# A change to a kernel

A Trainium2 kernel in raw Bass for eight cores. Each change is traced through the code before it is run; then its result is given, and at the end why.

## The inputs

From the reference program:

~~~python
kernel_name = 'mk_seq_postln_d2_jaxref_r8_5c4605'
~~~

The reference program's inputs, by name, type and shape, before any split over the cores:

~~~text
L0_attn_x: float32 [4, 1024, 128]
L0_attn_in_proj_w: float32 [4, 384, 128]
L0_attn_in_proj_b: float32 [4, 384]
L0_attn_out_proj_w: float32 [4, 128, 128]
L0_attn_out_proj_b: float32 [4, 128]
L0_attn_ffn1_w: float32 [4, 512, 128]
L0_attn_ffn1_b: float32 [4, 512]
L0_attn_ffn2_w: float32 [4, 128, 512]
L0_attn_ffn2_b: float32 [4, 128]
L0_attn_ln1_w: float32 [4, 128]
L0_attn_ln1_b: float32 [4, 128]
L0_attn_ln2_w: float32 [4, 128]
L0_attn_ln2_b: float32 [4, 128]
L0_attn_final_w: float32 [128]
L0_attn_final_b: float32 [128]
L0_ffn_w1_w: float32 [512, 128]
L0_ffn_w1_s: float32 [512]
L0_ffn_w2_w: float32 [512, 128]
L0_ffn_w2_s: float32 [512]
L0_ffn_h1_w: float32 [512, 512]
L0_ffn_h1_s: float32 [512]
L0_ffn_h2_w: float32 [512, 512]
L0_ffn_h2_s: float32 [512]
L0_ffn_w3_w: float32 [128, 512]
L0_ffn_w3_s: float32 [128]
L1_attn_Wq: float32 [128, 128]
L1_attn_bq: float32 [128]
L1_attn_Wk: float32 [128, 128]
L1_attn_bk: float32 [128]
L1_attn_Wv: float32 [128, 128]
L1_attn_bv: float32 [128]
L1_attn_Wp: float32 [128, 128]
L1_attn_bp: float32 [128]
L1_attn_lambda_q1: float32 [8, 1, 8]
L1_attn_lambda_k1: float32 [8, 1, 8]
L1_attn_lambda_q2: float32 [8, 1, 8]
L1_attn_lambda_k2: float32 [8, 1, 8]
L1_ffn_switch_w: float32 [128, 8]
L1_ffn_switch_b: float32 [8]
L1_ffn_w1: float32 [8, 128, 512]
L1_ffn_b1: float32 [8, 512]
L1_ffn_w2: float32 [8, 512, 128]
L1_ffn_b2: float32 [8, 128]
~~~

## The kernel

This version passes the check below. Parts that the changes do not touch are left out, as marked.

~~~python
import concourse.bass as bass
from concourse import mybir
from contextlib import ExitStack
import numpy as np
F32 = mybir.dt.float32
BF16 = mybir.dt.bfloat16
ALU = mybir.AluOpType
ACT = mybir.ActivationFunctionType
AX = mybir.AxisListType
CORES = 8
P = 128
B, T, D = 4, 1024, 128
LAYERS = 4
HEADS, HD = 16, 8
PAIRS = HEADS // 2
TEAM = 4
TEAMS = HEADS // TEAM
FF = 512
FT = FF // P
EXPERTS = 8
QT = T // P
HALF = T // 2
HT = HALF // P
EPS = 1e-5
SCALE = HD ** -0.5
LAMBDA_INIT = 0.8
BLOCK_TILES = ((0, 4), (4, 2), (6, 2))
NBLK = len(BLOCK_TILES)
HROWS = 64
Q_PARTS = (0, 0, 0, 1, 2, 1)
K_PARTS = (1, 2, 0, 0, 0, 1)
PART_BLOCKS = len(Q_PARTS)
PART_ROWS = PART_BLOCKS * HD
MAX_ROW = PART_ROWS + 6
EXTRA_ROWS = HROWS - PART_ROWS
ROW_BLOCKS = HROWS // HD
MASKED = -1e30
LOWEST = -3e38
LN1_W, LN1_B, LN2_W, LN2_B, BQ, BK, B1 = 0, 1, 2, 3, 4, 5, 6
N_COLS = B1 + FT
BV, BO, B2 = 0, 1, 2
# ... lines 42 to 58 stand in the diff
HIDDEN_STEPS = 1
GELU_STEPS = 2
FFN2_STEPS = 2
FFN2_ADD = 1.5
PROJ_ADD = 0.75
SPLIT_STEPS = 3.5
WRITE_STEPS = 4
NORM2 = 5
NORM4 = 6
NORM_STEP = 0.33
EARLY_FROM = 1
EARLY = 3
def token_cols(t):
    return slice((t % 4) * P, (t % 4 + 1) * P)
def tokens(b_):
    return b_.rearrange("p (t d) -> p t d", d=P)
# ... lines 75 to 81 stand in the diff
        self.first_diag = tile0 if causal else QT
        self.t0, self.st0, self.pv0 = t0, st0, pv0
# ... lines 84 to 93 stand in the diff
        self.ticks = len(self.st) // 2
        self.end = t0 + self.ticks - 1
        order = [j for j, _, _ in self.groups]
        self.last_group = [max(order.index(j) for _, _, j, _, _ in b) for b in self.st]
        self.at = {(h, j): (i, col) for i, b in enumerate(self.st) for col, h, j, _, _ in b}
        self.banks = []
        by_half = []
        for half in range(2):
            banks = []
            scores = [(r, h, kb, min(HALF, n - kb * HALF), causal and n - kb * HALF <= HALF)
                      for r in range(nt) for h in range(half, TEAM, 2)
                      for n in [(tile0 + r + 1) * P if causal else T] for kb in range((n + HALF - 1) // HALF)]
            for score in sorted(scores, key=lambda a: -a[3]):
                for b in banks:
                    col = b[-1][0] + b[-1][1][3]
                    if col + score[3] <= HALF:
                        b.append((col, score))
                        break
                else:
# ... lines 113 to 121 stand in the diff
        return slice(HROWS * (h % 2), HROWS * (h % 2 + 1))
    def first_col(self, j):
        return max(0, (j - self.first_diag) * P) if self.causal else 0
    def group_tick(self, i):
        _, after, more = self.groups[i]
        return self.t0 + (after + 1) // 2 - 1 + more
# ... lines 128 to 135 stand in the diff
class Plan:
    def __init__(self, units, pauses=()):
        self.units, self.total = units, units[-1].end + 1
        self.first, self.last = units[0].bank_ticks[0], units[-1].end + OUT_LAG + 1
        self.unit_at = {u.t0 + c: (u, c) for u in units for c in range(u.ticks)}
        ring = {g: [] for g in range(self.first, self.last + 1)}
        self.split_at, self.groups_at = {}, {}
        for u in units:
            for i in range(len(u.banks)):
                ring[u.bank_ticks[i]].append(("score", u, i))
        for u in units:
            ring[u.found + MAX_DELAY].append(("max", u, 0))
            ring[u.end + OUT_LAG].append(("out", u, 0))
            self.split_at.setdefault(u.found + 1, []).append(u)
            for i in range(len(u.groups)):
                self.groups_at.setdefault(u.group_tick(i) + PV_LAG, []).append((u, i))
        for g in pauses:
            to = g + EARLY_FROM
            for later in range(to + 1, min(to + EARLY, self.last) + 1):
                ring[to] += [a for a in ring.get(later, ()) if a[0] == "score"]
                if later in ring:
                    ring[later] = [a for a in ring[later] if a[0] != "score"]
        self.ring, self.place = {}, {}
        n = 0
        for g in range(self.first, self.last + 1):
            self.ring[g] = []
            for what, u, i in sorted(ring[g], key=lambda a: ("score", "max", "out").index(a[0])):
                self.ring[g].append((what, u, i, n))
                self.place[what, u.index, i] = n
                n += 1
class Side:
    def __init__(self, before, blk, ffn, project, final, start, pace=1.0):
        self.blk, (self.tile0, self.nt) = blk, BLOCK_TILES[blk]
        self.W = self.nt * P
        self.ffn, self.project, self.final = ffn, project, final
        self.first = project == 0 and blk == 0
        self.tiles = slice(self.tile0, self.tile0 + self.nt)
        self.cols = slice(self.tile0 * P, (self.tile0 + self.nt) * P)
        self.base = dict(before)
        norm = NORM2 if self.nt == 2 else NORM4
        self.moments_tick = NORM_STEP * self.nt
        steps = []
        if ffn is not None:
            steps += [("turn", 1, 1), ("proj", 1, PROJ_STEPS), ("norm", 0, norm), ("turn_norm", 1, TURN_STEPS)]
            steps += [(("hidden", f), 1, HIDDEN_STEPS) for f in range(FT)] + [("gelu", 0, GELU_STEPS), ("ffn2", 1, FFN2_STEPS)]
        if final:
            steps += [("norm2", 0, norm), ("sum", 0, 3), ("norm3", 0, norm)]
        if project is not None:
            steps += [("norm2", 0, norm), ("turn2", 1, TURN_STEPS), ("q", 1, 1), ("k", 1, 1), ("v", 1, 1),
                      ("split", 0, SPLIT_STEPS), ("write", 0, WRITE_STEPS)]
        self.step, item, tick = {}, before["items"], start
        for name, items, ticks in steps:
            self.step[name] = (int(np.ceil(tick)), item)
            item += items
            tick += ticks * pace
        self.norm_ticks, self.end = norm, tick
        norms = (ffn is not None) + (project is not None) + 2 * bool(final)
        made = {"items": item - before["items"], "norms": norms, "tiles": norms * self.nt, "ffn": int(ffn is not None),
                "projects": int(project is not None), "finals": int(final)}
        self.after = {k: before[k] + made[k] for k in before}
    NOTHING = {"items": 0, "norms": 0, "tiles": 0, "ffn": 0, "projects": 0, "finals": 0}
def build(nc, x_in, own_in, layer_wi, layer_wo, layer_f1, layer_f2, layer_cols, layer_rows,
# ... lines 198 to 201 left out
    with ctx:
# ... lines 203 to 210 left out
        minus_one = sb("minus_one", [P, 4, TEAM])
# ... lines 212 to 253 left out
        q_bufs = [sb(f"q_buf{i}", [P, PAIRS, nt * P], BF16) for i, (_, nt) in enumerate(BLOCK_TILES)]
# ... lines 255 to 265 left out
        all_parts = [sb(f"parts{i}", [P, 2, nt, TEAM, t0 + nt]) for i, (t0, nt) in enumerate(BLOCK_TILES)]
        neg_max = sb("neg_max", [P, 2, 4, TEAM])
        max_bf = sb("max_bf", [P, 2, 8 * TEAM], BF16)
        maxT = sb("maxT", [8 * TEAM, 2, P], BF16)
        o_sum = sb("o_sum", [P, 2, 4, TEAM, HD + 1])
        o_rec = sb("o_rec", [P, 2, 4, TEAM])
# ... lines 272 to 277 left out
        psum = ctx.enter_context(nc.psum_tensor("psum", [P, 8 * 512], F32))
# ... lines 279 to 282 left out
        def signals(stage, names):
            return {n: ctx.enter_context(nc.semaphore(f"{stage}_{n}")) for n in names.split()}
# ... lines 285 to 290 left out
        SC, SD = signals("causal", ATT + LOADED), signals("differential", ATT)
# ... lines 292 to 295 left out
        ST = signals("tern", "turned xnT gate up silu hidden h1 g1 h2 g2 w3 scaled sum" + LN)
        SM = signals("moe", "turned xnT bias_loaded loaded0 loaded1 loaded2 logits step gate hidden gelu y tmp acc stored lexp" + LN)
        def norm_begin(v, s, src, tiles, norms=0, at=0):
            for t in range(tiles):
                nc.vector.bn_stats(stats[:, at + t, :], src[:, t, :]).then_inc(s["stats"], 1)
            norm_moments(v, s, tiles, norms, at)
        def norm_moments(v, s, tiles, norms, at):
            v.wait_ge(s["stats"], tiles * (norms + 1))
            for t in range(tiles):
                nc.vector.bn_aggr(mv[:, at + t, :], stats[:, at + t, :]).then_inc(s["moments"], 1)
            v.wait_ge(s["moments"], tiles * (norms + 1))
            nc.vector.tensor_scalar(var_eps[:, at:at + tiles], mv[:, at:at + tiles, 1], EPS, None, ALU.add)\
                .then_inc(s["var"], 1)
        def norm_end(v, s, src, dst, tiles, norms=0, at=0):
            v.wait_ge(s["rstd"], norms + 1)
            for t in range(tiles):
                nc.vector.tensor_scalar(dst[:, t, :], src[:, t, :], mv[:, at + t, 0:1], rstd[:, at + t:at + t + 1],
# ... lines 313 to 316 left out
        def layer_norm_pool(g, s, tiles, norms=0, at=0):
            g.wait_ge(s["var"], norms + 1)
            nc.gpsimd.tensor_tensor(rstd[:, at:at + tiles], var_eps[:, at:at + tiles], neg_half[:, at:at + tiles], ALU.pow)\
# ... lines 320 to 323 left out
        def write_part(e, kind, part, src, cols, dst, order, signal):
            n = cols.stop - cols.start
            blocks = [i for i in range(len(order)) if order[i] == part]
            step = blocks[1] - blocks[0] if len(blocks) > 1 else 1
            e.dma_start(dst[kind, blocks[0]:blocks[-1] + 1:step, :, :, :, cols].rearrange("b d a h t -> (d a h) b t"),
                        src[:, part, 0:n].unsqueeze(1).broadcast_to([P, len(blocks), n])).then_inc(signal, 16)
# ... lines 330 to 370 left out
        def side_sync(a, sp):
# ... lines 372 to 376 left out
            if a.project is not None:
                l = a.project
                if l > 0:
                    yield a.step["v"][0]
                    for half in range(2):
                        sp.wait_ge(SC[f"q_loaded{a.blk}{half}"], 32 * l)
                        sp.wait_ge(SC[f"k_loaded{a.blk}{half}"], 32 * l)
                for part in range(3):
                    yield (a.step["v"][0] + 1, a.step["split"][0] + 2, a.step["write"][0])[part]
                    sp.wait_ge(s[("part1", "part2", "part3")[part]], 2 * b["projects"] + 2)
                    write_part(sp, 0, part, q_part, a.cols, q_rows, Q_PARTS, s["written"])
                    write_part(sp, 0, part, k_part, a.cols, k_rows, K_PARTS, s["written"])
# ... lines 389 to 393 left out
                if l > 0:
                    sp.wait_ge(SC["exp_done"], st_after[l - 1, a.blk])
                for half in range(2):
                    load_queries(sp, 0, q_bufs[a.blk], a.cols, half, SC[f"q_loaded{a.blk}{half}"])
                    load_keys(sp, 0, l % 2, a.cols, half, SC[f"k_loaded{a.blk}{half}"])
        def side_tensor(a, pe):
# ... lines 400 to 408 left out
            if a.ffn is not None:
# ... lines 410 to 412 left out
                pe.wait_ge(SC["normed"], units_after[l, a.blk])
# ... lines 414 to 439 left out
            if a.project is not None:
# ... lines 441 to 450 left out
                for o, name in enumerate("qk"):
# ... lines 452 to 461 left out
        def side_scalar(a, e):
# ... lines 463 to 480 left out
            if a.project is not None:
# ... lines 482 to 494 left out
                for full, part in ((q32, q_part), (k32, k_part)):
                    nc.scalar.activation(part[:, 0, 0:a.W], full[:, 0:a.W], ACT.Identity).then_inc(s["part1"], 1)
                for i, (full, part) in enumerate(((q32, q_part), (k32, k_part))):
                    yield a.step["split"][0] + 1 + i
                    e.wait_ge(s["rest"], 2 * b["projects"] + i + 1)
                    nc.scalar.activation(part[:, 1, 0:a.W], full[:, 0:a.W], ACT.Identity).then_inc(s["part2"], 1)
# ... lines 501 to 506 left out
        def side_gpsimd(a, g):
# ... lines 508 to 528 left out
            if a.project is not None:
                yield from side_norm_pool(a, g, which, "norm2")
                if not a.first:
                    yield from side_split(a, g, nc.gpsimd)
        def side_split(a, e, engine):
            s, b = SS, a.base
            for i, (full, part) in enumerate(((q32, q_part), (k32, k_part))):
                yield a.step["split"][0] + 0.5 * i
                e.wait_ge(s["part1"], 2 * b["projects"] + i + 1)
                engine.tensor_tensor(full[:, 0:a.W], full[:, 0:a.W], part[:, 0, 0:a.W],
                                     ALU.subtract).then_inc(s["rest"], 1)
            for i, (full, part) in enumerate(((q32, q_part), (k32, k_part))):
                yield a.step["split"][0] + 2 + 0.5 * i
                e.wait_ge(s["part2"], 2 * b["projects"] + i + 1)
                engine.tensor_tensor(part[:, 2, 0:a.W], full[:, 0:a.W], part[:, 1, 0:a.W],
# ... lines 544 to 561 left out
        def side_vector(a, v):
# ... lines 563 to 590 left out
            if a.project is not None:
                l = a.project
                if l == 0:
                    yield a.step["norm2"][0]
                    v.wait_ge(S0["x0" if a.blk == 0 else "x1"], 16)
# ... lines 596 to 614 left out
                if a.first:
                    yield from side_split(a, v, nc.vector)
        def beside(sides, part, engine):
            def all_parts():
                for a in sides:
                    yield from part(a, engine)
# ... lines 621 to 630 left out
        def attention(s, units, sides, kind):
            pauses = [a.step["gelu"][0] for a in sides if a.ffn is not None]
            plan = Plan(units, pauses)
            causal_kind = kind == 0
            queries_of = q_bufs if causal_kind else diff_bufs
            group_of = [u.pv0 + i for u in units for i in u.last_group]
            parts_of = all_parts if causal_kind else [all_parts[-1]] * 2
            ticks = range(plan.first, plan.last + 1)
# ... lines 639 to 642 left out
            def seen(b_, u, i):
                return b_[:, 0:u.st[i][-1][0] + u.st[i][-1][4]]
            with nc.Block() as block:
                @block.sync
                def _(sp):
# ... lines 648 to 652 left out
                    for g in ticks:
# ... lines 654 to 657 left out
                        for what, u, i, n in plan.ring[g]:
                            if what == "max":
                                sp.wait_ge(s["ring_free"], n + 1)
                                for h in range(2):
                                    r = HROWS * h + MAX_ROW
                                    sp.dma_start(queries_of[u.blk][r:r + 2, 2 * u.team:2 * u.team + 2, :],
                                                 maxT[4 * u.nt * h:4 * u.nt * (h + 1), u.index % 2, :])\
                                        .then_inc(s[f"max_rows{u.index % 2}"], 16)
                    run_side(float("inf"))
                    for par in range(2):
                        sp.wait_ge(s[f"max_rows{par}"], 32 * (len(units) // 2))
                @block.gpsimd
                def _(g):
                    run_side = beside(sides, side_gpsimd, g)
                    def split_max(u):
                        g.wait_ge(s["max_found"], u.index + 1)
                        if u.index >= 2:
                            g.wait_ge(s["ring_full"], plan.place["max", u.index - 2, 0] + 1)
                        nm = neg_max[:, u.index % 2, 0:u.nt].rearrange("p t (a h) -> p h a t", h=2)
                        halves = max_bf[:, u.index % 2, 0:8 * u.nt].rearrange("p (h l a t) -> p h l a t", h=2, l=2, a=2)
                        nc.gpsimd.tensor_copy(halves[:, :, 0], nm).then_inc(s["max_step"], 1)
                        g.wait_ge(s["max_step"], u.index + 1)
                        nc.gpsimd.tensor_tensor(halves[:, :, 1], nm, halves[:, :, 0],
                                                ALU.subtract).then_inc(s["max_ready"], 1)
                    def normalise(u, n):
                        p, nt, tile0 = u.index % 2, u.nt, u.tile0
                        g.wait_ge(s["ring_free"], n + 1)
                        if u is not units[-1]:
                            nc.gpsimd.tensor_tensor(o_rec[:, p, 0:nt], o_sum[:, p, 0:nt, :, HD], minus_one[:, 0:nt, :],
                                                    ALU.pow).then_inc(s["o_step"], 1)
                            g.wait_ge(s["o_step"], u.index + 1)
                        else:
                            g.wait_ge(s["o_last"], 1)
                        nc.gpsimd.tensor_tensor(
                            attn[:, tile0:tile0 + nt, TEAM * HD * u.team:TEAM * HD * (u.team + 1)]
                            .rearrange("p t (h d) -> p t h d", h=TEAM),
                            o_sum[:, p, 0:nt, :, 0:HD],
                            o_rec[:, p, 0:nt].unsqueeze(3).broadcast_to([P, nt, TEAM, HD]), ALU.mult)\
                            .then_inc(s["normed"], 1)
                    if causal_kind:
                        nc.gpsimd.memset(neg_half[:], -0.5).then_inc(S0["memset"], 1)
                        g.wait_ge(S0["memset"], 1)
                        run_side(plan.first - 1)
                        set_up_pool(g)
                        g.wait_ge(S0["memset"], MEMSETS)
                    for tick in ticks:
                        run_side(tick)
                        for u in plan.split_at.get(tick, ()):
                            split_max(u)
                        for what, u, i, n in plan.ring.get(tick - 1, ()):
                            if what == "out":
                                normalise(u, n)
                    for what, u, i, n in plan.ring[plan.last]:
                        if what == "out":
                            normalise(u, n)
                    run_side(float("inf"))
                @block.tensor
                def _(pe):
                    run_side = beside(sides, side_tensor, pe)
                    def ring(n):
                        if n >= RING:
                            pe.wait_ge(s["ring_free"], n - RING + 1)
                        return ring_bank(n)
                    def open_scores(u, i, n):
                        if i == 0 and u.team % (TEAMS // 2) == 0:
                            half = u.team // (TEAMS // 2)
                            if causal_kind:
                                pe.wait_ge(s[f"q_loaded{u.blk}{half}"], 32 * (u.layer + 1))
                                for b in range(u.blk + 1):
                                    pe.wait_ge(s[f"k_loaded{b}{half}"], 32 * (u.layer + 1))
                            else:
                                pe.wait_ge(SPROJ[f"q_loaded{u.blk}{half}"], 32)
                                pe.wait_ge(SPROJ[f"k_loaded{half}"], 64)
                        ring(n)
                    def score(u, i, n, step):
                        at, part = divmod(step, 3)
                        col, (r, head, kb, m, diagonal) = u.banks[i][at]
                        half, pair, rows = *u.place(head), u.rows(head)
                        if part == 0:
                            mm = nc.tensor.matmul(ring_bank(n)[:, col:col + m], queries_of[u.blk][rows, pair, r * P:(r + 1) * P],
                                                  k_buf[rows, u.layer % 2, pair, kb * HALF:kb * HALF + m],
                                                  start=True, stop=not diagonal)
                        elif diagonal:
                            first = col + m - P + (part - 1) * HROWS
                            mm = nc.tensor.matmul(ring_bank(n)[:, first:first + HROWS], later[rows, 0, part - 1, :],
                                                  eye[rows, :], start=False, stop=part == 2)
                        if step == 3 * len(u.banks[i]) - 1 - 2 * (not diagonal):
                            mm.then_inc(s["ring_full"], 1)
                    def open_turned(u, i, n):
                        if i == 0:
                            pe.wait_ge(s[f"max_rows{u.index % 2}"], 32 * (u.index // 2 + 1))
                        if n >= ST_RING:
                            pe.wait_ge(s["exp_done"], n - ST_RING + 1)
                    def turned_scores(u, i, n, step):
                        at, part = divmod(step, 3)
                        col, head, j, c0, w = u.st[i][at]
                        half, pair, rows = *u.place(head), u.rows(head)
                        diagonal = j >= u.first_diag
                        if part == 0:
                            mm = nc.tensor.matmul(st_bank(n)[:, col:col + w], k_buf[rows, u.layer % 2, pair, j * P:(j + 1) * P],
                                                  queries_of[u.blk][rows, pair, c0:u.W], start=True, stop=not diagonal)
                        elif diagonal:
                            first = col + (part - 1) * HROWS
                            mm = nc.tensor.matmul(st_bank(n)[:, first:first + HROWS], later[rows, 1, part - 1, :],
                                                  eye[rows, :], start=False, stop=part == 2)
                        if step == 3 * len(u.st[i]) - 1 - 2 * (not diagonal):
                            mm.then_inc(s["st_full"], 1)
                    def fill(banks):
                        for what, u, i, n in banks:
                            if what == "score":
                                open_scores(u, i, n)
                            else:
                                open_turned(u, i, n)
                        for step in range(3 * max(len((u.banks if what == "score" else u.st)[i]) for what, u, i, n in banks)):
                            for what, u, i, n in banks:
                                if what == "score" and step < 3 * len(u.banks[i]):
                                    score(u, i, n, step)
                                elif what == "turned" and step < 3 * len(u.st[i]):
                                    turned_scores(u, i, n, step)
                    def values(u, g):
                        j, after, _ = u.groups[g]
                        pe.wait_ge(s["exp_done"], u.st0 + after)
                        if g == 0:
                            if u.index > 0:
                                pe.wait_ge(s["o_evac"], u.index)
                            if causal_kind and u.team == 0:
                                pe.wait_ge(SS["free"], values_ready[u.layer, u.blk])
                        c0 = u.first_col(j)
                        for h in range(TEAM):
                            i, col = u.at[h, j]
                            mm = nc.tensor.matmul(bank(PV_BANK)[32 * h:32 * h + HD + 1, c0:u.W],
                                                  v_augs[u.layer % 2][:, j, TEAM * u.team + h, :],
                                                  probs[:, (u.st0 + i) % PROBS, col:col + u.W - c0],
                                                  start=g == 0, stop=g == len(u.groups) - 1, skip_group_check=True)
                        mm.then_inc(s["pv_done"], 1)
                    def turn_max(u, n):
                        dst = ring(n)
                        pe.wait_ge(s["max_ready"], u.index + 1)
                        nc.tensor.transpose(dst[0:8 * u.nt, 0:P // 2].bitcast(BF16), max_bf[:, u.index % 2, 0:8 * u.nt],
                                            identb[:, :]).then_inc(s["ring_full"], 1)
                    def turn_out(u, n):
                        dst = ring(n)
                        pe.wait_ge(s["o_evac"], u.index + 1)
                        for t in range(u.nt):
                            mm = nc.tensor.transpose(dst[:, token_cols(t)], o_sb[:, u.index % 2, token_cols(t)], ident[:, :])
                        mm.then_inc(s["ring_full"], 1)
                    if causal_kind:
                        run_side(plan.first - 1)
                        pe.wait_ge(S0["memset"], MEMSETS)
                        for t in range(4):
                            nc.tensor.matmul(bank(PV_BANK)[:, token_cols(t)], zeros[:, :], zeros[:, :],
                                             start=True, stop=True)
                    for g in ticks:
                        items = plan.ring[g]
                        banks = [a for a in items if a[0] == "score"]
                        u_, c = plan.unit_at.get(g, (None, 0))
                        if u_:
                            banks += [("turned", u_, i, u_.st0 + i) for i in (2 * c, 2 * c + 1)]
                        for at in range(0, len(banks), 2):
                            fill(banks[at:at + 2])
                        for what, u, i, n in items:
                            if what == "max":
                                turn_max(u, n)
                        for u, i in plan.groups_at.get(g, ()):
                            values(u, i)
                        for what, u, i, n in items:
                            if what == "out":
                                turn_out(u, n)
                        run_side(g)
                    run_side(float("inf"))
                @block.scalar
                def _(a):
                    run_side = beside(sides, side_scalar, a)
                    def evacuate(u):
                        a.wait_ge(s["pv_done"], u.pv0 + len(u.groups))
                        if u.index >= 2:
                            a.wait_ge(s["ring_full"], plan.place["out", u.index - 2, 0] + 1)
                        nc.scalar.activation(o_sb[:, u.index % 2, 0:u.W], bank(PV_BANK)[:, 0:u.W], ACT.Identity)\
                            .then_inc(s["o_evac"], 1)
                    ended = {u.end + EVAC_LAG: u for u in units}
                    if causal_kind:
                        a.wait_ge(S0["memset"], 1)
                        nc.scalar.activation(lam_exp[:, 0, :], neg_half[:, 0:HEADS // 2], ACT.Exp)
                        run_side(plan.first - 1)
                    for g in ticks:
# ... lines 843 to 846 left out
                        for i in (2 * c, 2 * c + 1) if u else ():
                            n = u.st0 + i
# ... lines 849 to 855 left out
                def _(v):
                    run_side = beside(sides, side_vector, v)
                    def row_max(u, i, n):
                        v.wait_ge(s["ring_full"], n + 1)
                        parts = parts_of[u.blk][:, u.index % 2]
                        scores = u.banks[i]
                        col, (r, h, kb, m, _) = scores[0]
# ... lines 863 to 867 left out
                        else:
                            for col, (r, h, kb, m, _) in scores:
# ... lines 870 to 874 left out
                        if i == len(u.banks) - 1:
                            v.wait_ge(s["ring_free"], n + 1)
                            if u.index >= 2:
                                v.wait_ge(s["max_ready"], u.index - 1)
                            nc.vector.tensor_reduce(neg_max[:, u.index % 2, 0:u.nt, :],
                                                    parts, op=ALU.max,
                                                    axis=AX.X, negate=True).then_inc(s["max_found"], 1)
                    def copy_max(u, n):
                        v.wait_ge(s["ring_full"], n + 1)
                        if u.index >= 2:
                            v.wait_ge(s[f"max_rows{u.index % 2}"], 32 * (u.index // 2))
                        nc.vector.tensor_copy(maxT[0:8 * u.nt, u.index % 2, :],
                                              ring_bank(n)[0:8 * u.nt, 0:P // 2].bitcast(BF16)).then_inc(s["ring_free"], 1)
                    def copy_out(u, n):
                        v.wait_ge(s["ring_full"], n + 1)
                        if u.index >= 2:
                            v.wait_ge(s["normed"], u.index - 1)
                        src = ring_bank(n)[:, 0:u.W].rearrange("p (t h c) -> p t h c", t=u.nt, h=TEAM)
                        nc.vector.tensor_copy(o_sum[:, u.index % 2, 0:u.nt], src[:, :, :, 0:HD + 1])\
                            .then_inc(s["ring_free"], 1)
                        if u is units[-1]:
                            v.wait_ge(s["ring_free"], n + 1)
                            nc.vector.reciprocal(o_rec[:, u.index % 2, 0:u.nt], o_sum[:, u.index % 2, 0:u.nt, :, HD])\
                                .then_inc(s["o_last"], 1)
                    if causal_kind:
# ... lines 900 to 902 left out
                        run_side(plan.first - 1)
                        v.wait_ge(S0["low"], NBLK)
                    for g in ticks:
                        run_side(g)
                        for at, (what, u, i, n) in enumerate(plan.ring[g]):
                            run_side(g + at / len(plan.ring[g]))
                            if what == "score":
                                row_max(u, i, n)
                            elif what == "max":
# ... lines 912 to 915 left out
        def turned_half(a, turned, signal, dst, b0, h):
            a.wait_ge(turned, 4 * (h + 1))
            nc.scalar.activation(dst[:, h * HALF:(h + 1) * HALF], bank(b0 + h), ACT.Identity).then_inc(signal, 1)
        def tail_stage():
# ... lines 920 to 922 left out
            turned = xnT[:, HALF:T]
# ... lines 924 to 927 left out
            with nc.Block() as block:
                @block.sync
                def _(sp):
# ... lines 931 to 936 left out
                    for h in range(2):
                        for part in range(3):
                            sp.wait_ge(p[("k_part1", "k_part2", "k_part3")[part]], h + 1)
                            write_part(sp, 1, part, k_part, halves[h], k_rows, K_PARTS, p["k_written"])
                            if h == 1:
                                sp.wait_ge(p[("q_part1", "q_part2", "q_part3")[part]], 1)
                                write_part(sp, 1, part, q_part, halves[0], q_rows, Q_PARTS, p["q_written"])
# ... lines 944 to 950 left out
                def _(g):
# ... lines 952 to 956 left out
                def _(pe):
                    run_side = beside(last_sides, side_tensor, pe)
                    def turn(h):
                        for t in range(HT):
                            mm = nc.tensor.transpose(bank(TURN)[:, token_cols(t)], x[:, tiles[h].start + t, :], ident[:, :])
                        mm.then_inc(s["turned"], 1)
                    def gates(h, run):
                        pe.wait_ge(s["xnT"], (1, 2)[h])
                        for f in range(FT):
# ... lines 966 to 968 left out
                            elif h:
                                pe.wait_ge(s["g2"], FT * h)
                            for i, (w, signal) in enumerate(((tw1, s["gate"]), (tw2, s["up"]))):
                                nc.tensor.matmul(bank(2 * i + f % 2), w[:, f * P:(f + 1) * P], turned, start=True, stop=True)\
                                    .then_inc(signal, 1)
                                run(1 + 2 * f + i)
                    def layer(h, which, f, run):
# ... lines 976 to 987 left out
                    def last_layer(h, run):
# ... lines 989 to 991 left out
                        for t in range(HT):
                            to, = (b for b, (first, last) in SUMS[h] if first <= t < last)
# ... lines 994 to 1020 left out
                    for which in range(2):
                        for f in range(FT):
                            layer(0, which, f, run_side)
# ... lines 1024 to 1029 left out
                    layer(1, 0, 0, nothing)
                    layer(1, 0, 1, nothing)
                    pe.wait_ge(s["scaled"], 1)
                    project(0)
                    for which, f in [(0, f) for f in range(2, FT)] + [(1, f) for f in range(FT)]:
                        layer(1, which, f, nothing)
# ... lines 1036 to 1040 left out
                def _(a):
                    run_side = beside(last_sides, side_scalar, a)
                    count = [0]
                    def copy_turned(dst):
                        count[0] += 1
                        a.wait_ge(s["turned"], count[0])
# ... lines 1047 to 1063 left out
                    def second_part(full, part, rest, n, signal):
                        a.wait_ge(rest, n)
                        nc.scalar.activation(part[:, 1, :], full[:, :], ACT.Identity).then_inc(signal, 1)
                    copy_turned(turned)
# ... lines 1068 to 1077 left out
                    copy_turned(turned)
# ... lines 1079 to 1098 left out
                def _(v):
# ... lines 1100 to 1107 left out
                    def add_up(h):
                        for n, (b, (first, last)) in enumerate(SUMS[h]):
                            where = slice(spare[h].start + first, spare[h].start + last)
                            mine = x[:, tiles[h].start + first:tiles[h].start + last, :]
                            v.wait_ge(s["w3"], HT * h + last)
                            nc.vector.tensor_tensor(xb[:, where, :], tokens(bank(b))[:, first:last],
                                                    over_tiles(trows[:, S_W3, :], last - first), ALU.mult)\
# ... lines 1115 to 1118 left out
                            for t in range(first, last):
# ... lines 1120 to 1129 left out
                    def third_part(full, part, ready, n, signal):
                        v.wait_ge(ready, n)
                        nc.vector.tensor_tensor(part[:, 2, :], full[:, :], part[:, 1, :], ALU.subtract).then_inc(signal, 1)
# ... lines 1133 to 1177 left out
        def differential_stage():
            s = SF
            with nc.Block() as block:
                @block.gpsimd
                def _(g):
# ... lines 1183 to 1186 left out
                def _(v):
# ... lines 1188 to 1197 left out
                def _(a):
                    turned_half(a, s["attn_turned"], s["attnT"], xnT, 0, 0)
                @block.tensor
                def _(pe):
# ... lines 1202 to 1207 left out
        def experts_stage():
            s, loaded = SM, experts_loaded
            with nc.Block() as block:
                @block.sync
                def _(sp):
# ... lines 1213 to 1219 left out
                def _(g):
                    layer_norm_pool(g, s, HT)
                @block.tensor
                def _(pe):
                    turn_tensor(pe, s["turned"], x_own, HT, 0)
# ... lines 1225 to 1240 left out
                def _(a):
                    turned_half(a, s["turned"], s["xnT"], xnT, 0, 0)
# ... lines 1243 to 1252 left out
                def _(v):
# ... lines 1254 to 1325 left out
        units = make_units([(l, i, t0, nt, True) for l in range(LAYERS) for i, (t0, nt) in enumerate(BLOCK_TILES)])
        last_unit = {(u.layer, u.blk): u for u in units}
        st_after = {k: u.st0 + len(u.st) for k, u in last_unit.items()}
        pv_after = {k: u.pv0 + len(u.groups) for k, u in last_unit.items()}
        units_after = {k: u.index + 1 for k, u in last_unit.items()}
# ... lines 1331 to 1336 left out
        for l in range(LAYERS):
            for i in range(NBLK):
                start = max(sides[-1].end - 3 * (sides[-1].project is not None), last_unit[l, i].end + SIDE_LAG)
                sides.append(Side(sides[-1].after, i, l, l + 1 if l + 1 < LAYERS else None, l + 1 == LAYERS, start,
                                  SIDE_PACE))
        last_sides = [Side(sides[-2].after, NBLK - 1, LAYERS - 1, None, True, 0, LAST_PACE)]
        values_ready = {(a.project, a.blk): a.step["v"][1] + 1 for a in sides if a.project is not None}
        attention(SC, units, sides[:-1], 0)
# ... lines 1345 to 1348 left out
def kernel(**inputs):
# ... lines 1350 to 1352 left out
    bf16 = np.dtype(ml_dtypes.bfloat16)
    g = {k: np.asarray(v) for k, v in inputs.items()}
# ... lines 1355 to 1358 left out
    def spread(v):
        return np.broadcast_to(v[None], (P,) + v.shape)
    def tiles(w):
        return w.reshape(-1, P, w.shape[-1]).transpose(1, 0, 2)
    order = np.arange(D).reshape(PAIRS, 2, HD).transpose(2, 0, 1).reshape(D)
    def qkv(w_t):
        return np.concatenate([w_t[:, order], w_t[:, D + order], w_t[:, 2 * D:]], 1)
    layer_cols = np.stack([np.concatenate([
# ... lines 1367 to 1369 left out
    layer_rows = np.stack([spread(np.stack([a("in_proj_b")[i, 2 * D:], a("out_proj_b")[i], a("ffn2_b")[i]]))
                           for i in range(LAYERS)])
    tail_cols = np.concatenate([columns(g["L0_ffn_" + n]) for n in ("w1_s", "w2_s", "h1_s", "h2_s")]
                               + [columns(g["L1_attn_bq"][order]), columns(g["L1_attn_bk"][order])], 1)
    tail_rows = spread(np.stack([a("final_w"), a("final_b"), g["L0_ffn_w3_s"], g["L1_attn_bv"], g["L1_attn_bp"]]))
    lambdas = spread(np.stack([g["L1_attn_lambda_" + n][:, 0, :] for n in ("q1", "k1", "q2", "k2")]))
    pos = np.arange(T)
    ident = np.eye(P, dtype=np.float32)
    at = np.arange(P)
    eye = np.eye(HROWS, dtype=np.float32)[at % HROWS].astype(bf16)
    masked = np.where(at[:, None] > at[None, :], MASKED, 0.0)
    later = np.stack([masked.reshape(2, HROWS, P), masked.T.reshape(2, HROWS, P)])
    later = np.concatenate([later.transpose(2, 0, 1, 3)] * 2).astype(bf16)
    slopes = ((2.0 ** -(2.0 ** -(np.log2(HEADS) - 3))) ** np.arange(1, HEADS + 1)).astype(np.float32)
    q_heads = np.zeros((2, HEADS, EXTRA_ROWS, T), bf16)
    rest = slopes.copy()
    for i in range(3):
        part = rest.astype(bf16)
        q_heads[0, :, 2 * i:2 * i + 2, :] = part[:, None, None]
        rest = rest - part.astype(np.float32)
    q_extra = q_heads.reshape(2, PAIRS, 2, EXTRA_ROWS // HD, HD, T).transpose(0, 3, 4, 1, 2, 5)
    k_extra = np.zeros((EXTRA_ROWS, T), bf16)
# ... lines 1392 to 1396 left out
    halves = np.eye(2, dtype=np.float32)
    arrays = {
        "x": x_tiles[0], "own": spread(halves[0]),
        "layer_wi": np.stack([qkv(w.T) for w in a("in_proj_w")]),
        "layer_wo": a("out_proj_w").transpose(0, 2, 1),
        "layer_f1": a("ffn1_w").transpose(0, 2, 1),
        "layer_f2": np.stack([tiles(a("ffn2_w")[i].T) for i in range(LAYERS)]),
# ... lines 1404 to 1408 left out
        "diff_w": qkv(np.concatenate([g["L1_attn_Wq"].T, g["L1_attn_Wk"].T, g["L1_attn_Wv"].T], 1)),
# ... lines 1410 to 1412 left out
        "moe_w2": np.stack([tiles(g["L1_ffn_w2"][e]) for e in range(EXPERTS)]),
# ... lines 1414 to 1419 left out
    for name in arrays:
        arrays[name] = np.ascontiguousarray(arrays[name])
# ... lines 1422 to 1426 left out
    per_core = [dict(shared, in_x=np.ascontiguousarray(x_tiles[c // 2]),
                     in_own=np.ascontiguousarray(spread(halves[c % 2]))) for c in range(CORES)]
    result = run_bass_kernel_spmd(nc, per_core, core_ids=list(range(CORES)))
    o = np.stack([result.results[c]["out"] for c in range(CORES)])
    return o.transpose(0, 2, 1, 3).reshape(B, T, D)
~~~

## The check

Each version is built for the chip and then run in the instruction-level simulator with its race detector on. The run must end, and the outputs must be finite and agree with the reference within bounds. A version can fail by a data race, a semaphore race, a deadlock, NaN or inf, wrong values, a read of memory that it has not written, or a refusal by the build. The simulator fills memory that was never written with NaN and refuses most reads of bytes that still belong to an earlier tile.

## Change 1, to the kernel above

~~~diff
--- before.py
+++ after.py
@@ -42,17 +42,23 @@
 S_W1, S_W2, S_H1, S_H2, T_BQ, T_BK = 0, 4, 8, 12, 16, 17
 N_TCOLS = 18
 FIN_W, FIN_B, S_W3, T_BV, T_BP = range(5)
-LEAD = 14
+A_LEAD = 14
+A_LENGTH = 6.67
+B_LEAD = 20
+B_LENGTH = 7.3
+C_LEAD = 14
+C_LENGTH = 8
+PASS_ONE = ((A_LEAD, A_LENGTH), (B_LEAD, B_LENGTH), (C_LEAD, C_LENGTH))
 MAX_DELAY = 2
 PV_LAG = 2
 EVAC_LAG = 3
 OUT_LAG = 4
-SIDE_LAG = 6
+SIDE_LAG = 7
 RING = 3
 ST_RING = 3
 ST_BANK0, PV_BANK, SIDE_BANK = RING, RING + ST_RING, RING + ST_RING + 1
 PROBS = 12
-SIDE_PACE = 0.8
+SIDE_PACE = 0.9
 LAST_PACE = 1.1
 TURN_STEPS = 1.5
 PROJ_STEPS = 1
@@ -75,7 +81,7 @@
 def over_tiles(row, n):
     return row.unsqueeze(1).broadcast_to([P, n, row.shape[-1]])
 class Unit:
-    def __init__(self, index, layer, blk, tile0, nt, team, causal, t0, st0, pv0):
+    def __init__(self, index, layer, blk, tile0, nt, team, causal, t0, st0, pv0, first, length):
         self.index, self.layer, self.blk, self.team, self.causal = index, layer, blk, team, causal
         self.tile0, self.nt, self.W = tile0, nt, nt * P
         self.keys = tile0 + nt if causal else QT
@@ -84,10 +90,8 @@
         def piece(col, h, j):
             return col, h, j, self.first_col(j), self.W - self.first_col(j)
         if nt == 4:
-            self.st = [[piece(0, h, 0)] for h in range(TEAM)]
-            self.st += [[piece(0, h, 1), piece(3 * P, h, 3)] for h in range(TEAM)]
-            self.st += [[piece(0, h, 2), piece(2 * P, h + 2, 2)] for h in range(2)]
-            self.groups = [(0, 4, 0), (1, 8, 0), (3, 8, 1), (2, 10, 0)]
+            self.st = [[piece(0, h, j)] for j in range(self.keys) for h in range(TEAM)]
+            self.groups = [(j, TEAM * (j + 1), 0) for j in range(self.keys)]
         else:
             self.st = [[piece(0, h, j), piece(self.W, h, j + 1)] for j in range(0, self.keys, 2) for h in range(TEAM)]
             self.groups = [(j, TEAM * (j // 2 + 1), int(j % 2 and j + 1 < self.keys)) for j in range(self.keys)]
@@ -113,9 +117,8 @@
                     banks.append([(0, score)])
             by_half.append(banks)
         self.banks = [b for both in zip(*by_half) for b in both]
-        first = t0 - LEAD
-        self.bank_ticks = [first + i * self.ticks // len(self.banks) for i in range(len(self.banks))]
-        self.found = first + self.ticks - 1
+        self.bank_ticks = [int(np.floor(first + i * length / len(self.banks))) for i in range(len(self.banks))]
+        self.found = int(np.ceil(first + length)) - 1
     def place(self, h):
         return h % 2, 2 * self.team + h // 2
     def rows(self, h):
@@ -128,8 +131,11 @@
 def make_units(blocks):
     units, t0, st0, pv0 = [], 0, 0, 0
     for layer, blk, tile0, nt, causal in blocks:
+        lead, length = PASS_ONE[blk if causal else -1]
+        block_start = t0
         for team in range(TEAMS):
-            u = Unit(len(units), layer, blk, tile0, nt, team, causal, t0, st0, pv0)
+            u = Unit(len(units), layer, blk, tile0, nt, team, causal, t0, st0, pv0,
+                     block_start - lead + team * length, length)
             units.append(u)
             t0, st0, pv0 = t0 + u.ticks, st0 + len(u.st), pv0 + len(u.groups)
     return units
~~~

### Trace

1. The diff, hunk by hunk.
- Constants: `LEAD` is removed. `PASS_ONE` gives a lead and a length per block. `SIDE_LAG` goes from 6 to 7 and `SIDE_PACE` from 0.8 to 0.9.
- `Unit.__init__` takes `first, length`.
- nt==4 units: `st` becomes 16 one-piece banks and `groups` becomes j=0..3. This touches the `st_bank` ring, `probs` slots, `exp_done`, `pv_done` and PV_BANK.
- `bank_ticks` and `found` are fractional. This touches the score ring, `parts`, `neg_max`, `max_bf`, `maxT` and `max_rows`.
- `make_units` passes `block_start - lead + team * length`.

2. New st list for block A (tile0=0, keys=4).
- W=512 and `first_diag`=0. Bank i=4j+h holds `piece(0,h,j)`, with widths 512, 384, 256 and 128. None passes 512 fp32, so each fits one PSUM bank.
- `len(st)`=16, so ticks=8 and banks 2c, 2c+1 cover c=0..7. Does each bank signal `st_full` once? Every j is diagonal, so the test is step == 3*1-1 = 2. It hits the part 2 matmul, which is the last one.
- The mask goes to `first = col + (part-1)*64`, the first 128 columns of the piece. That is the diagonal tile, since c0=128j.
- `seen` gives 0 + width, exactly what was written. Exp therefore reads no stale column.

3. Groups: (0,4),(1,8),(2,12),(3,16).
- `values` waits `exp_done` st0+4(j+1), and `at[h,j]` = 4j+h is below that bound. The probs read starts at col 0 with width 512-128j, all of it filled.
- `start=g==0` falls on j=0, which writes columns 0:512 of each head's quadrant. By the Trainium skill's PSUM page, a first matmul clears the `has_written` bits of the bank on the quadrants it writes. Each head has its own 32-partition quadrant, so no head clears another.
- Groups j=1..3 then add on written columns. Is every j counted once? Yes. The sum is the old one in another order.

4. Probs reuse with PROBS=12.
- Slot 4j is filled near tick t0+2j and consumed at `group_tick + PV_LAG` = t0+2j+1+2. It is refilled by bank n+12 at t0+2j+6, so the consuming matmuls come three ticks earlier in the plan.
- `last_group` gives j for banks 4j..4j+3. The scalar engine's reuse wait stands in omitted lines, but `group_of` feeds it correctly.
- PV_BANK: the last group is at t0+9, evacuation at end+3=t0+10, and the next unit's group 0 at t0+11 behind `o_evac`. No cycle.

5. Score banks per unit.
- A: per half the widths are 2x512, 2x384, 2x256 and 2x128, which pack into 5 banks, so 10 in all. B packs 12 and C 16.
- A, ticks relative to block start: team 0 is at floor(-14+0.667i) = -14..-8, with found = ceil(-7.33)-1 = -8. Team 1 has found -1 and team 2 found 6. Team 3 starts at 6.01, its i=9 falls at 12.013→12, and found is 12.
- In general the last bank is below first+length and found is ceil of that minus 1, so found is never before it.

6. Can units interleave in the ring?
- A spans 32 ticks, so B starts its first pass at A+32-20=12, the same tick as A team 3's last bank. `ring` is appended in unit order and the sort by kind is stable, so A's bank keeps the smaller n.
- B ends at 12+29.2=41.2 (founds 19, 26, 33, 41). C starts at 56-14=42 (founds 49, 57, 65, 73). The next A starts at 88-14=74, after C's end at 74. Order is monotone everywhere.

7. The parity buffers with the longer lead.
- For `neg_max`, the reduce waits `max_ready` ≥ index-1, which is the split of unit index-2. For `max_bf`, the split waits `ring_full` of max index-2. For `maxT`, the copy waits `max_rows` 32*(index//2). In the causal stage `parts` is per block and parity and touched only by the vector engine; unit u+2 writes it after `copy_max(u)`, whose `ring_full` wait follows unit u's `max_found` and `max_ready`.
- Can the PE wait on `max_rows` be met by other increments? Unit u+2's DMAs come after `copy_max(u+2)`, which waits for both DMAs of unit u. So 32*(index//2+1) can only mean unit u's own rows. The DMA page asks for the full count, and this wait has it.
- Rows are ready before use: max is at found+2. A team 0: -6<0. B team 0: 21<32. C team 0: 51<56. C team 3: 75<80.

8. The max rows in `q_bufs`. The first pass reads rows 54-55 for its own pair, and the max DMA writes only pairs 2*team..2*team+1 of the same block, after `max_found`. Each team has its own pairs, so running ahead overwrites nothing that another team still scores. Reload for the next layer waits `exp_done` of `st_after`, which is derived from the new lengths.

9. Pairing in `fill`.
- Score counts per tick can now be odd, so a pair may be (score, turned), or the last A bank with the first B bank. Each bank holds heads of one half only, hence one row tile per fill of a PSUM bank. Within one fill of a bank the row-tile collision the PSUM page warns of cannot arise; between fills it rests on the `ring_free` and `exp_done` waits.
- `open_scores` of B then waits `q_loaded` before A's last matmul is issued. Is that a cycle? `ring(n+1)` needs only `ring_free` n-1 with RING=3. The load comes from the previous layer's side, see step 10.

10. Sides at pace 0.9, ticks relative to a layer (88 long).
- Side A: start 31+7=38, 35.5*0.9=31.95, end 69.95, write at 67. The next A pass begins at 74.
- Side B: start max(66.95, 62)=66.95, end 97.1, write at 94. The next B pass begins at 88+12=100.
- Side C: start 94.1, end 124.25, write at 121. The next C pass begins at 130.
- The following layer's A is again max(121.25, 126), so the pattern repeats. Every load precedes its wait in the plan. The exact tick of the load yield is in omitted lines.

11. Pauses and same-tick waits.
- Gelu ticks are 51, 79 and 106, so scores of the three ticks after 52, 80 and 107 move up. At 80 about six banks gather while the PE side work there (`ffn2`) is awaited by the vector at norm2, tick 82. A moved last bank would need the split of two units earlier, many ticks back.
- `ring[to]` exists: in the last layer B's pause gives 80, below its final tick 92.
- Side starts 38 ≥ normalise tick 36 for `normed`.

12. Causal=False units use `PASS_ONE[-1]` = (14, 8). With 8-tick units, block_start-14+8*team equals the old t0-14, and floor(i*8/16) equals i*8//16. Nothing moves there.

13. Does any printed line still name `LEAD`? None does. The initial sides' starts are in omitted lines 1331 to 1336, so this cannot be settled from what is printed. The removal looks complete.

14. Weighing. No fault was found in printed lines. The riskiest new access is the first pass running many units ahead over two-deep `maxT` and `max_bf`. `v.wait_ge(s[f"max_rows{u.index % 2}"], 32 * (u.index // 2))` and the split's `ring_full` wait close it. Residual risks are a scheduling cycle among unseen yields and an unseen use of `LEAD`. The forecast is a pass.

Verdict before the run: it passes the check (chance of passing: 82 in 100).

### Result

The version failed with a data race.

~~~text
PsumBankConflict: PSUM bank conflict (core 0): DVE READ(psum) and the earlier PE WRITE(psum) both use PSUM bank 0, partitions 0-31, and nothing orders them: the earlier instruction is PE instruction #65 and engine DVE is only synchronized with PE instructions through #62.
Prior Instruction I-1253 :  PE Matmult out=[dt.float32@psum_set+448:[[4096, 128], [1, 64]]] in=[dt.bfloat16@eye_set+4096:[[64, 64], [1, 64]], dt.bfloat16@later_set+32896:[[512, 64], [1, 128]]] start_tensor_calc=False stop_tensor_calc=True tile_size=(64, 128) tile_position=(64, 0)  update:S[causal_ring_full]++1
Current Instruction I-11630 : DVE TensorReduce wait:S[causal_ring_full]>=10 out=[dt.float32@parts0_set+20:[[128, 128], [8, 2], [1, 2]]] in=[dt.float32@psum_set:[[4096, 128], [128, 4], [1, 128]]] op=AluOpType.max axis=AxisListType.X  update:S[causal_ring_free]++1
~~~

## Trying a fix

DVE's `row_max` of n=9 waits `causal_ring_full` ≥ 10 and reads bank 0 (9 % 3). PE #65, n=9's last mask matmul, writes it and carries n=9's increment. Yet DVE is synchronized only through PE #62. In block A, team 0's i=9 (two 256-wide scores, last step 5) and team 1's i=0 (n=10, one score, last step 2) both fall on tick -8: floor(-7.997) and floor(-7.33). `fill` interleaves them, so n=10 signals first, as the tenth count, three matmuls early. Fractional `bank_ticks` broke the old even pairing; block C also holds diagonal banks followed by non-diagonal ones. Completion must follow ring order. Choosing pairs in the tick loop covers unit borders, odd offsets and the banks moved by pauses, and leaves the new schedule alone.

~~~diff
--- before.py
+++ after.py
@@ -781,4 +781,10 @@
                                 elif what == "turned" and step < 3 * len(u.st[i]):
                                     turned_scores(u, i, n, step)
+                    def last_step(what, u, i, n):
+                        if what == "score":
+                            pieces, diagonal = u.banks[i], u.banks[i][-1][1][4]
+                        else:
+                            pieces, diagonal = u.st[i], u.st[i][-1][2] >= u.first_diag
+                        return 3 * len(pieces) - 1 - 2 * (not diagonal)
                     def values(u, g):
                         j, after, _ = u.groups[g]
@@ -820,6 +826,10 @@
                         if u_:
                             banks += [("turned", u_, i, u_.st0 + i) for i in (2 * c, 2 * c + 1)]
-                        for at in range(0, len(banks), 2):
-                            fill(banks[at:at + 2])
+                        while banks:
+                            two = (len(banks) > 1 and banks[0][0] == banks[1][0]
+                                   and last_step(*banks[0]) <= last_step(*banks[1]))
+                            count = 2 if two else 1
+                            fill(banks[:count])
+                            banks = banks[count:]
                         for what, u, i, n in items:
                             if what == "max":
~~~

A pair is now filled together only when both banks signal the same semaphore and the earlier one signals no later; equal steps keep list order. Every `ring_full` and `st_full` count then stands for its own bank. The number of increments and the plan stay the same, and fewer waits are coupled. The remaining risk is a second fault of the longer lead or of the side schedule in left-out lines, such as a wait cycle or a buffer reused early. Chance of passing: 82 in 100.

The patched version passed the check.

The pass confirms that the order of signals was the fault and that nothing else stood behind it in the check; the patched version was not run on a chip. The patch cures it and keeps the new schedule. It gives up the interleaving of pairs whose earlier bank has the later last step, and of a score bank with a turned one, which signals another semaphore and needed no split. Block C does hold diagonal banks before non-diagonal ones, but with `C_LENGTH = 8` and 16 banks its pairs stay even.

## Why change 1 failed

The deciding rule comes from the code: a wait for n + 1 on a counting semaphore means "bank n is finished" only if the increments come in the order of n. Before the change every interleaved pair of score banks came from `zip(*by_half)` with equal steps, which kept that order. By the PSUM page, a PE write and a VectorE read in one bank and quadrant at once raise `PSUM_COLLISION` and mostly give wrong data, so a chip is exposed too (not run).

The trace in hindsight. Step 9 went wrong. It saw that a pair may be "the last A bank with the first B bank", but asked only about row tiles and a wait cycle. Step 6 closed with "Order is monotone everywhere", which is the order of n, not of the increments. Step 2 counted steps for the turned banks only.

Step 5 had the numbers at hand: ten A banks 0.667 tick apart leave some ticks with one bank, and team 0's last bank shares tick -8 with team 1's first. It also counted the packing, from which the unequal piece counts follow.

In the passing kernel `first + i * self.ticks // len(self.banks)` gave two banks per tick (10 in 5, 12 in 6, 16 in 8). Step 14 ranked the two-deep buffers as the main risk; the patched version passes with those buffers untouched.

To carry over. When a change alters which banks are filled interleaved under one counting semaphore, write out every kind of pair that now forms and check that its increments come in the order in which the consumer counts them. The first unequal pair here, n=3 and n=4 at tick -12, has the shorter bank first and is in order; the first pair out of order is n=9 with n=10. Ordered bank numbers do not show that.
